# A change to a kernel

A Trainium2 kernel in Tile for eight cores. Each change is traced through the code before it is run; then its result is given, and at the end why.

## The inputs

From the reference program:

~~~python
kernel_name = 'mk_prb_d2_jaxref_r8_9daaf6'
~~~

The reference program's inputs, by name, type and shape, before any split over the cores:

~~~text
L0_attn_encodings: bfloat16 [8, 512, 128]
L0_attn_attn_w: bfloat16 [384, 128]
L0_attn_attn_b: bfloat16 [384]
L0_attn_out_w: bfloat16 [128, 128]
L0_attn_out_b: bfloat16 [128]
L0_ffn_w_fc: bfloat16 [512, 128]
L0_ffn_b_fc: bfloat16 [512]
L0_ffn_w_proj: bfloat16 [128, 512]
L0_ffn_b_proj: bfloat16 [128]
L1_attn_Wq: bfloat16 [128, 128]
L1_attn_Wkv: bfloat16 [256, 128]
L1_attn_Wo: bfloat16 [128, 128]
L1_ffn_Wg: bfloat16 [8, 128, 512]
L1_ffn_Wu: bfloat16 [8, 128, 512]
L1_ffn_Wd: bfloat16 [8, 512, 128]
~~~

## The kernel

This version passes the check below.

~~~python
import ml_dtypes
import numpy as np
import concourse.tile as tile
from concourse import mybir
F32 = mybir.dt.float32
BF16 = mybir.dt.bfloat16
I32 = mybir.dt.int32
AF = mybir.ActivationFunctionType
ALU = mybir.AluOpType
AX = mybir.AxisListType
P = 128
T = 4
H = 16
NE = 8
FT = 4
SCALE = 8.0 ** -0.5
LN_EPS = 1e-5
DEN_EPS = 1e-8
EXP_SET = "natural_log_exp_and_others"
GROUP = [list(range(8))]
MB = 3
def input_shard_spec():
    return {"L0_attn_encodings": (("core_a", "core_b", "hbm"), None, None)}
def _consts():
    ident = np.eye(P, dtype=np.float32)
    p = np.arange(P)
    mask = np.zeros((P, 4, P), np.float32)
    for j in range(4):
        mask[(p // 8) % 4 == j, j, :] = 1.0
    return np.concatenate([ident, mask.reshape(P, 4 * P)], axis=1).astype(ml_dtypes.bfloat16)
def kernel(tc, ins, outs):
    nc = tc.nc
    out = outs[0]
    x_in = ins["L0_attn_encodings"]
    cst_d = nc.inline_tensor(_consts(), name="kconsts")
    import contextlib
    with contextlib.ExitStack() as ctx:
        cp = ctx.enter_context(tc.sbuf_pool(name="cp", bufs=1))
        wk = ctx.enter_context(tc.sbuf_pool(name="wk", bufs=4))
        pp = ctx.enter_context(tc.sbuf_pool(name="pp", bufs=7))
        ps_s = ctx.enter_context(tc.psum_pool(name="ps_s", bufs=2))
        ps_v = ctx.enter_context(tc.psum_pool(name="ps_v", bufs=1))
        ps_m = ctx.enter_context(tc.psum_pool(name="ps_m", bufs=MB))
        ctx.enter_context(tc.manual_schedule())
        def ct(name, shape, dt=BF16):
            return cp.tile(shape, dt, name=name)
        xb = ct("xb", [P, T, P])
        nc.sync.dma_start(out=xb[:], in_=x_in[0].rearrange("(t p) d -> p t d", p=P))
        w0 = ct("w0", [P, 4, P])
        nc.sync.dma_start(out=w0[:, 0:3, :], in_=ins["L0_attn_attn_w"].rearrange("(c p) i -> p c i", p=P))
        cst = ct("cst", [P, 5 * P])
        nc.sync.dma_start(out=cst[:], in_=cst_d[:, :])
        ident = cst[:, 0:P]
        mask3 = cst[:, P:].rearrange("p (j q) -> p j q", j=4)
        brow = ct("brow", [1, 9 * P])
        def row(name):
            return ins[name].rearrange("(o n) -> o n", o=1)
        nc.sync.dma_start(out=brow[:, 0 : 3 * P], in_=row("L0_attn_attn_b"))
        wfc = ct("wfc", [P, T, P])
        nc.sync.dma_start(out=wfc[:], in_=ins["L0_ffn_w_fc"].rearrange("(t p) d -> p t d", p=P))
        nc.sync.dma_start(out=brow[:, 3 * P : 7 * P], in_=row("L0_ffn_b_fc"))
        wpj = ct("wpj", [P, 4 * P])
        nc.sync.dma_start(out=wpj[:], in_=ins["L0_ffn_w_proj"][:, :])
        nc.sync.dma_start(out=w0[:, 3, :], in_=ins["L0_attn_out_w"][:, :])
        nc.sync.dma_start(out=brow[:, 7 * P : 8 * P], in_=row("L0_ffn_b_proj"))
        nc.sync.dma_start(out=brow[:, 8 * P :], in_=row("L0_attn_out_b"))
        w1 = ct("w1", [P, 4, P])
        nc.sync.dma_start(out=w1[:, 0, :], in_=ins["L1_attn_Wq"][:, :])
        nc.sync.dma_start(out=w1[:, 1:3, :], in_=ins["L1_attn_Wkv"].rearrange("(c p) d -> p c d", p=P))
        nc.sync.dma_start(out=w1[:, 3, :], in_=ins["L1_attn_Wo"][:, :])
        wg = ct("wg", [P, NE, FT * P])
        wu = ct("wu", [P, NE, FT * P])
        wd = ct("wd", [P, NE, FT, P])
        nc.sync.dma_start(out=wu[:], in_=ins["L1_ffn_Wu"].rearrange("e d f -> d e f"))
        nc.sync.dma_start(out=wg[:], in_=ins["L1_ffn_Wg"].rearrange("e d f -> d e f"))
        nc.sync.dma_start(out=wd[:], in_=ins["L1_ffn_Wd"].rearrange("e (p c) d -> p e c d", c=FT))
        nc.scalar.preload_act_table_set(EXP_SET)
        epst = ct("epst", [P, 1], F32)
        nc.vector.memset(epst[:], LN_EPS)
        ones = ct("ones", [P, 4 * P])
        nc.vector.memset(ones[:], 1.0)
        one1 = ones[0:1, 0:P]
        held = [0]
        def mtile(name, dt=F32):
            held[0] += 1
            assert held[0] <= MB, name
            return ps_m.tile([P, 512 if dt == F32 else 1024], dt, name=name, tag="m")
        def mfree():
            held[0] -= 1
        def room(k=1):
            return held[0] + k <= MB
        bg = []
        def add(prio, gen):
            bg.append([prio, len(bg), gen])
            bg.sort(key=lambda g: (g[0], g[1]))
        def slot(width=3):
            for g in list(bg[:width]):
                try:
                    next(g[2])
                except StopIteration:
                    bg.remove(g)
        def drain(pred):
            n = 0
            while not pred():
                slot(4)
                n += 1
                assert n < 2000
        done = set()
        def transposes(pt, srcs):
            for i, s in enumerate(srcs):
                nc.tensor.transpose(pt[:, i * P : (i + 1) * P], s, ident)
        def quant_scale(src3, nb, nm):
            am = wk.tile([P, nb], F32, name=f"am_{nm}", tag="am", bufs=4)
            nc.vector.tensor_reduce(am[:], src3, axis=AX.X, op=ALU.max, apply_absolute_value=True)
            yield
            nc.vector.tensor_scalar(am[:], am[:], 2.0**-126, None, op0=ALU.max)
            ai = am[:].bitcast(I32)
            yield
            nc.vector.tensor_scalar(ai, ai, 0x7F800000, None, op0=ALU.bitwise_and)
            yield
            mg = wk.tile([P, nb], F32, name=f"mg_{nm}", tag="mg", bufs=4)
            nc.vector.tensor_scalar(mg[:], am[:], 1.5 * 2.0**20, None, op0=ALU.mult)
            yield
            return mg
        def quant(dst3, src3, nb, nm, e1, e2):
            mg = yield from quant_scale(src3, nb, nm)
            mb = mg[:].unsqueeze(2).broadcast_to([P, nb, 32])
            tmp = wk.tile([P, nb, 32], F32, name=f"qt_{nm}", tag="qt", bufs=4)
            e1.tensor_tensor(tmp[:], src3, mb, op=ALU.add)
            yield
            e2.tensor_tensor(dst3, tmp[:], mb, op=ALU.subtract)
            yield
        def b32(ap):
            return ap.rearrange("p (b k) -> p b k", k=32)
        def flat(t3):
            return t3[:].rearrange("p c d -> p (c d)")
        def bn(src, mv, nm):
            st = wk.tile([P, 6], F32, name=f"st_{nm}", tag="st", bufs=4)
            nc.vector.bn_stats(st[:], src)
            nc.vector.bn_aggr(mv, st[:])
        w0T = ct("w0T", [P, 4, P])
        w1T = ct("w1T", [P, 4, P])
        wTs = [w0T, w1T]
        xnT = [ct(f"xnT{l}", [P, T * P]) for l in range(2)]
        kT = [ct(f"kT{l}", [P, T * P]) for l in range(2)]
        qm = [ct(f"qm{l}", [P, T, 4 * P]) for l in range(2)]
        va = [ct(f"va{l}", [P, T, H * 9]) for l in range(2)]
        for l in range(2):
            nc.gpsimd.memset(va[l][:], 1.0)
        xn = ct("xn", [P, T, P], F32)
        xnb = ct("xnb", [P, T, P])
        xq = ct("xq", [P, T * P])
        xqT = ct("xqT", [P, T * P])
        wfq = ct("wfq", [P, T, P])
        wfT = ct("wfT", [P, T * P])
        wpq = ct("wpq", [P, 4 * P])
        wpT = ct("wpT", [P, 4, P])
        hg = ct("hg", [P, T, 512], F32)
        xres = ct("xres", [P, T, P], F32)
        x1 = ct("x1", [P, T, P], F32)
        y1 = ct("y1", [P, T, P], F32)
        rec = ct("rec", [P, 2, T, H], F32)
        qb = brow[0:1, 0 : 3 * P].rearrange("o (h c d) -> o c h d", h=H, c=3)
        def mm_k(l, t, n):
            pk = mtile(f"pk{l}_{t}")
            sl = slice(t * P, (t + n) * P)
            if l == 0:
                nc.tensor.matmul(pk[:, 0 : n * P], bq2[0:1, P : 2 * P], ones[0:1, 0 : n * P], start=True, stop=False)
            nc.tensor.matmul(pk[:, 0 : n * P], wTs[l][:, 1, :], xnT[l][:, sl], start=l == 1, stop=True)
            return pk
        def mm_q(l, t, n):
            pq = mtile(f"pq{l}_{t}")
            sl = slice(t * P, (t + n) * P)
            if l == 0:
                nc.tensor.matmul(pq[:, 0 : n * P], bq2[0:1, 0:P], ones[0:1, 0 : n * P], start=True, stop=False)
            nc.tensor.matmul(pq[:, 0 : n * P], wTs[l][:, 0, :], xnT[l][:, sl], start=l == 1, stop=True)
            return pq
        def mm_v(l, t, n):
            pv = mtile(f"pvv{l}_{t}")
            for i in range(n):
                o = pv[:, i * P : (i + 1) * P]
                if l == 0:
                    nc.tensor.matmul(o, one1, bq2[0:1, 2 * P :], start=True, stop=False)
                nc.tensor.matmul(o, xnT[l][:, (t + i) * P : (t + i + 1) * P], wTs[l][:, 2, :], start=l == 1, stop=True)
            return pv
        def ev_k(l, t, n, pk, eng):
            dst = kT[l][:, t * P : (t + n) * P]
            eng(dst, pk[:, 0 : n * P])
            mfree()
        def ev_q(l, t, pq, i):
            pqb = pq[:, i * P : (i + 1) * P].unsqueeze(1).broadcast_to([P, 4, P])
            nc.vector.tensor_tensor(qm[l][:, t + i, :].rearrange("p (j q) -> p j q", j=4), pqb, mask3, op=ALU.mult)
        def ev_v(l, t, n, pv, eng):
            o = va[l][:, t : t + n, :].rearrange("p t (h e) -> p (t h) e", e=9)[:, :, 0:8]
            eng(o, pv[:, 0 : n * P].rearrange("p (th e) -> p th e", e=8))
            mfree()
        dve_copy = nc.vector.tensor_copy
        act_copy = nc.scalar.copy
        bq2 = ct("bq2", [1, 3 * P])
        mv0 = ct("mv0", [P, T, 2], F32)
        rs0 = ct("rs0", [P, T], F32)
        nc.gpsimd.tensor_copy(bq2[:].rearrange("o (c h d) -> o c h d", c=3, h=H), qb)
        pw = mtile("pw0", BF16)
        transposes(pw, [w0[:, c, :] for c in range(3)])
        bn(xb[:, 0, :], mv0[:, 0, :], "x0")
        nc.scalar.activation(rs0[:, 0:1], mv0[:, 0:1, 1], AF.Ln, bias=epst[:])
        nc.scalar.activation(rs0[:, 0:1], rs0[:, 0:1], AF.Exp, scale=-0.5)
        for t in range(1, T):
            bn(xb[:, t, :], mv0[:, t, :], f"x{t}")
        nc.scalar.activation(rs0[:, 1:], mv0[:, 1:, 1], AF.Ln, bias=epst[:])
        nc.scalar.activation(rs0[:, 1:], rs0[:, 1:], AF.Exp, scale=-0.5)
        nc.scalar.copy(w0T[:, 0:3, :].rearrange("p c (h d) -> p c h d", h=H), pw[:, 0 : 3 * P].rearrange("p (h c d) -> p c h d", h=H, c=3))
        mfree()
        def ln0(dst, t):
            nc.vector.tensor_scalar(dst[:, t, :], xb[:, t, :], mv0[:, t, 0:1], rs0[:, t : t + 1], op0=ALU.subtract, op1=ALU.mult)
        ln0(xnb, 0)
        px = mtile("px0", BF16)
        transposes(px, [xnb[:, 0, :]])
        act_copy(xnT[0][:, 0:P], px[:, 0:P])
        mfree()
        ln0(xnb, 1)
        q0, k0 = mm_q(0, 0, 1), mm_k(0, 0, 1)
        ev_q(0, 0, q0, 0)
        mfree()
        ev_k(0, 0, 1, k0, act_copy)
        v0 = mm_v(0, 0, 1)
        ev_v(0, 0, 1, v0, act_copy)
        def g_qkv0(t, n):
            for i in range(n):
                if t + i > 1:
                    ln0(xnb, t + i)
            yield
            while not room():
                yield
            px = mtile(f"px{t}", BF16)
            transposes(px, [xnb[:, t + i, :] for i in range(n)])
            yield
            dve_copy(xnT[0][:, t * P : (t + n) * P], px[:, 0 : n * P])
            mfree()
            yield
            while not room(2):
                yield
            pq, pk = mm_q(0, t, n), mm_k(0, t, n)
            yield
            for i in range(n):
                ev_q(0, t, pq, i)
                yield
            mfree()
            ev_k(0, t, n, pk, dve_copy)
            done.add(("qk0", t))
            yield
            while not room():
                yield
            pv = mm_v(0, t, n)
            yield
            ev_v(0, t, n, pv, dve_copy)
            for i in range(n):
                done.add(("qkv0", t + i))
        def g_xq():
            for t in range(T):
                ln0(xn, t)
                yield
            yield from quant(b32(xq[:]), b32(flat(xn)), 16, "xq", nc.vector, nc.vector)
            while not room():
                yield
            px = mtile("pxq", BF16)
            transposes(px, [xq[:, t * P : (t + 1) * P] for t in range(T)])
            yield
            dve_copy(xqT[:], px[:, 0 : 4 * P])
            mfree()
            done.add("xq")
        def g_wf():
            yield from quant(b32(flat(wfq)), b32(flat(wfc)), 16, "wf", nc.gpsimd, nc.gpsimd)
            yield
            while not room():
                yield
            px = mtile("pwf", BF16)
            transposes(px, [wfq[:, c, :] for c in range(4)])
            yield
            dve_copy(wfT[:], px[:, 0 : 4 * P])
            mfree()
            done.add("wf")
        def g_res():
            while not room():
                yield
            pb = mtile("pb")
            nc.tensor.matmul(pb[:, 0:P], one1, brow[0:1, 7 * P : 8 * P], start=True, stop=False)
            nc.tensor.matmul(pb[:, 0:P], one1, brow[0:1, 8 * P :], start=False, stop=True)
            yield
            bbc = ct("bbc", [P, P], F32)
            dve_copy(bbc[:], pb[:, 0:P])
            mfree()
            yield
            for t in range(T):
                nc.gpsimd.tensor_tensor(xres[:, t, :], xb[:, t, :], bbc[:], op=ALU.add)
                yield
            done.add("res")
        def g_wT(src, dst, key):
            while not room():
                yield
            px = mtile(f"p{key}", BF16)
            transposes(px, src)
            yield
            dve_copy(dst, px[:, 0 : len(src) * P])
            mfree()
            done.add(key)
        def g_wp():
            yield from quant(b32(wpq[:]), b32(wpj[:]), 16, "wp", nc.gpsimd, nc.gpsimd)
            yield
            yield from g_wT([wpq[:, c * P : (c + 1) * P] for c in range(4)], flat(wpT), "wp")
        def g_ffn(t):
            hq = wk.tile([P, 512], BF16, name=f"hq{t}", tag="hq")
            yield from quant(b32(hq[:]), b32(hg[:, t, :]), 16, f"h{t}", nc.vector, nc.vector)
            while not (room() and "wp" in done and "res" in done):
                yield
            px = mtile(f"phT{t}", BF16)
            transposes(px, [hq[:, c * P : (c + 1) * P] for c in range(4)])
            yield
            hT = wk.tile([P, 512], BF16, name=f"hT{t}", tag="hT")
            dve_copy(hT[:], px[:, 0 : 4 * P])
            mfree()
            yield
            while not room():
                yield
            pj = mtile(f"pj{t}")
            for c in range(4):
                nc.tensor.matmul(pj[:, 0:P], hT[:, c * P : (c + 1) * P], wpT[:, c, :], start=(c == 0), stop=(c == 3))
            yield
            nc.vector.tensor_tensor(xres[:, t, :], pj[:, 0:P], xres[:, t, :], op=ALU.add)
            mfree()
            done.add(("ffn", t))
        pvt = {}
        def norm(l, t):
            pv = pvt.pop((l, t))
            p9 = pv[:, 0 : H * 9].rearrange("p (h e) -> p h e", e=9)
            rsl = rec[:, l, t, :]
            if l == 1:
                dsl = wk.tile([P, H], F32, name=f"den{t}", tag="den")
                nc.vector.tensor_copy(dsl[:], p9[:, :, 8])
                nc.vector.scalar_tensor_tensor(dsl[:], dsl[:], DEN_EPS, dsl[:], op0=ALU.mult, op1=ALU.add)
                nc.vector.reciprocal(rsl, dsl[:])
            else:
                nc.vector.reciprocal(rsl, p9[:, :, 8])
            o = wk.tile([P, P], BF16, name=f"ao{l}_{t}", tag="ao")
            nc.vector.tensor_tensor(o[:].rearrange("p (h e) -> p h e", e=8), p9[:, :, 0:8], rsl.unsqueeze(2).broadcast_to([P, H, 8]), op=ALU.mult)
            return o
        def g_chain(l, t, o):
            while not room():
                yield
            px = mtile(f"poT{l}{t}", BF16)
            transposes(px, [o[:]])
            yield
            oT = wk.tile([P, P], BF16, name=f"aoT{l}_{t}", tag="aoT")
            dve_copy(oT[:], px[:, 0:P])
            mfree()
            yield
            while not (room() and ("ow" if l == 0 else "w1") in done and (l == 1 or ("ffn", t) in done)):
                yield
            pa = mtile(f"pa{l}{t}")
            nc.tensor.matmul(pa[:, 0:P], oT[:], wTs[l][:, 3, :], start=True, stop=True)
            yield
            if l == 1:
                nc.vector.tensor_tensor(y1[:, t, :], pa[:, 0:P], x1[:, t, :], op=ALU.add)
                mfree()
                done.add(("y1", t))
                return
            nc.vector.tensor_tensor(x1[:, t, :], pa[:, 0:P], xres[:, t, :], op=ALU.add)
            mfree()
            mv = wk.tile([P, 2], F32, name=f"mv1_{t}", tag="mv1")
            bn(x1[:, t, :], mv[:], f"y{t}")
            yield
            rs = wk.tile([P, 1], F32, name=f"rs1_{t}", tag="rs1")
            nc.scalar.activation(rs[:], mv[:, 1:2], AF.Ln, bias=epst[:])
            yield
            nc.scalar.activation(rs[:], rs[:], AF.Exp, scale=-0.5)
            yield
            xn1 = wk.tile([P, P], BF16, name=f"xn1_{t}", tag="xn1")
            nc.vector.tensor_scalar(xn1[:], x1[:, t, :], mv[:, 0:1], rs[:], op0=ALU.subtract, op1=ALU.mult)
            yield
            while not (room() and "w1" in done):
                yield
            px = mtile(f"px1{t}", BF16)
            transposes(px, [xn1[:]])
            yield
            dve_copy(xnT[1][:, t * P : (t + 1) * P], px[:, 0:P])
            mfree()
            done.add(("xn1T", t))
            yield
            while not room(2):
                yield
            pq, pk = mm_q(1, t, 1), mm_k(1, t, 1)
            yield
            ev_q(1, t, pq, 0)
            mfree()
            ev_k(1, t, 1, pk, dve_copy)
            done.add(("qk1", t))
            yield
            while not room():
                yield
            pv = mm_v(1, t, 1)
            yield
            ev_v(1, t, 1, pv, dve_copy)
            done.add(("qkv1", t))
            for u in PRE:
                add(30 + t, g_upre(t, u))
        upre = {}
        PRE = (1, 3)
        def mm_gate(dst, w, e, t):
            we = w[:, e, :].rearrange("p (f c) -> p c f", c=FT)
            xt = xnT[1][:, t * P : (t + 1) * P]
            for c in range(FT):
                nc.tensor.matmul(dst[:, c * P : (c + 1) * P], we[:, c, :], xt, start=True, stop=True)
        def g_upre(t, u):
            up = ct(f"upre{t}_{u}", [P, 2, 512])
            for ii in range(2):
                while not room():
                    yield
                pu = mtile(f"pu{t}_{u}_{ii}")
                mm_gate(pu, wu, 2 * u + ii, t)
                yield
                dve_copy(up[:, ii, :], pu[:])
                mfree()
                yield
            upre[(t, u)] = up
        units = []
        for l in range(2):
            for t in range(T):
                for n, kt in enumerate([t] + list(range(t))):
                    for u in range(2):
                        units.append((l, t, kt, u))
        def qk(unit):
            l, t, kt, u = unit
            drain(lambda: (l, t) == (0, 0) or (f"qk{l}", t) in done or (f"qkv{l}", t) in done)
            sc = ps_s.tile([P, 2, 512], F32, name=f"sc{l}_{t}_{kt}_{u}", tag="sc")
            for ii in range(2):
                r = slice(32 * (2 * u + ii), 32 * (2 * u + ii) + 32)
                nc.tensor.matmul(sc[:, ii, :], kT[l][r, kt * P : (kt + 1) * P], qm[l][r, t, :], start=True, stop=True)
            return sc
        left = {}
        for un in units:
            left[un[:2]] = left.get(un[:2], 0) + 1
        def pv_mm(unit, pe):
            l, t, kt, u = unit
            drain(lambda: (l, t) == (0, 0) or (f"qkv{l}", t) in done)
            first = (l, t) not in pvt
            if first:
                pvt[(l, t)] = ps_v.tile([P, 512], F32, name=f"pv{l}_{t}", tag="pv")
            pv = pvt[(l, t)]
            left[(l, t)] -= 1
            for ii in range(2):
                for j in range(4):
                    h = 4 * (2 * u + ii) + j
                    nc.tensor.matmul(pv[:, h * 9 : h * 9 + 9], pe[:, ii, j * P : (j + 1) * P], va[l][:, kt, h * 9 : h * 9 + 9], start=first, stop=left[(l, t)] == 0 and ii == 1 and j == 3, skip_group_check=True)
                    first = False
            if left[(l, t)] == 0:
                o = norm(l, t)
                add(t if l == 0 else 20 + t, g_chain(l, t, o))
        add(10, g_qkv0(1, 1))
        add(11, g_xq())
        add(12, g_wf())
        add(13, g_qkv0(2, 2))
        add(14, g_wT([w0[:, 3, :]], w0T[:, 3, :], "ow"))
        add(15, g_wp())
        add(15, g_res())
        add(16, g_wT([w1[:, c, :] for c in range(4)], flat(w1T), "w1"))
        def gelu_phase():
            drain(lambda: "xq" in done and "wf" in done and held[0] == 0)
            for t in range(T):
                pf = ps_m.tile([P, 512], F32, name=f"pf{t}", tag="m")
                nc.tensor.matmul(pf[:], one1, brow[0:1, 3 * P : 7 * P], start=True, stop=False)
                nc.tensor.matmul(pf[:], xqT[:, t * P : (t + 1) * P], wfT[:], start=False, stop=True)
                nc.scalar.activation(hg[:, t, :], pf[:], AF.Gelu)
                add(17, g_ffn(t))
            nc.scalar.preload_act_table_set(EXP_SET)
        pend = []
        nxt = qk(units[0])
        for n, un in enumerate(units):
            if un == (0, 2, 2, 0):
                gelu_phase()
            sc = nxt
            if n + 1 < len(units):
                nxt = qk(units[n + 1])
            l, t, kt, u = un
            pe = pp.tile([P, 2, 512], BF16, name=f"pe{l}_{t}_{kt}_{u}", tag="pe")
            nc.scalar.activation(pe[:], sc[:], AF.Exp, scale=SCALE)
            age = 1
            if kt == t:
                pe3 = pe[:].rearrange("p a (j q) -> p (a j) q", q=P)
                nc.gpsimd.affine_select(pe3, pe3, pattern=[[0, 8], [1, P]], compare_op=ALU.is_ge, fill=0.0, base=0, channel_multiplier=-1)
                age = 3
            slot()
            pend.append((n + age, un, pe))
            for p in [p for p in pend if p[0] <= n]:
                pend.remove(p)
                pv_mm(p[1], p[2])
            slot()
        every = [ct(f"ev{t}", [P, 8, P]) for t in range(T)]
        outv = out.rearrange("r (t p) d -> t p r d", p=P)
        munits = [(t, u) for t in range(T) for u in range(NE // 2)]
        def gate(unit):
            t, u = unit
            drain(lambda: ("xn1T", t) in done)
            gp = ps_s.tile([P, 2, 512], F32, name=f"gp{t}_{u}", tag="sc")
            for ii in range(2):
                mm_gate(gp[:, ii, :], wg, 2 * u + ii, t)
            return gp
        pys = {}
        def down(unit, hh):
            t, u = unit
            if t not in pys:
                pys[t] = ps_v.tile([P, 512], F32, name=f"py{t}", tag="pv")
            py = pys[t]
            for ii in range(2):
                e = 2 * u + ii
                for c in range(FT):
                    nc.tensor.matmul(py[:, 0:P], hh[:, ii, c * P : (c + 1) * P], wd[:, e, c, :], start=(e == 0 and c == 0), stop=(e == NE - 1 and c == FT - 1))
            if u == NE // 2 - 1:
                drain(lambda: ("y1", t) in done)
                ob = wk.tile([P, P], BF16, name=f"ob{t}", tag="ob", bufs=4)
                nc.vector.tensor_tensor(ob[:], py[:, 0:P], y1[:, t, :], op=ALU.add)
                with tc.collective(replica_groups=GROUP, shared_outs=[every[t][:]], sems=1) as cc:
                    (recv,) = cc.sems
                    cc.remote_dma_broadcast_einops(every[t][:], ob[:], remote_sem=recv, repeat="R p f -> S p R f")
                    cc.wait_inc(recv, 16, acquire=[every[t][:]])
                nc.sync.dma_start(out=outv[t], in_=every[t][:])
        for p in list(pend):
            slot()
            pv_mm(p[1], p[2])
        nxt = gate(munits[0])
        prev = None
        for n, un in enumerate(munits):
            t, u = un
            gp = nxt
            sg = wk.tile([P, 2, 512], BF16, name=f"sg{t}_{u}", tag="sg", bufs=3)
            nc.scalar.activation(sg[:], gp[:], AF.Silu)
            if n + 1 < len(munits):
                nxt = gate(munits[n + 1])
            slot()
            hh = wk.tile([P, 2, 512], BF16, name=f"hh{t}_{u}", tag="hh", bufs=3)
            if u in PRE:
                drain(lambda: (t, u) in upre)
                nc.vector.tensor_tensor(flat(hh), flat(sg), flat(upre[(t, u)]), op=ALU.mult)
            else:
                for ii in range(2):
                    drain(lambda: room())
                    up = mtile(f"up{t}_{u}_{ii}")
                    mm_gate(up, wu, 2 * u + ii, t)
                    nc.vector.tensor_tensor(hh[:, ii, :], sg[:, ii, :], up[:], op=ALU.mult)
                    mfree()
            if prev is not None:
                down(*prev)
            slot()
            prev = (un, hh)
        down(*prev)
        assert not bg, bg
~~~

## The check

Each version is built for the chip and then run in the instruction-level simulator with its race detector on. The run must end, and the outputs must be finite and agree with the reference within bounds. A version can fail by a data race, a semaphore race, a deadlock, NaN or inf, wrong values, a read of memory that it has not written, or a refusal by the build. The simulator fills memory that was never written with NaN and refuses most reads of bytes that still belong to an earlier tile. Tile gives a tile its slot at its first write; tiles of one tag take their slots in the order in which the code first writes them, while other ready work may be reordered; a deadlock over slots is found when the kernel is built.

## Change 1, to the kernel above

~~~diff
--- before.py
+++ after.py
@@ -41,7 +41,6 @@
         ps_s = ctx.enter_context(tc.psum_pool(name="ps_s", bufs=2))
         ps_v = ctx.enter_context(tc.psum_pool(name="ps_v", bufs=1))
         ps_m = ctx.enter_context(tc.psum_pool(name="ps_m", bufs=MB))
-        ctx.enter_context(tc.manual_schedule())
         def ct(name, shape, dt=BF16):
             return cp.tile(shape, dt, name=name)
         xb = ct("xb", [P, T, P])
@@ -80,31 +79,18 @@
         ones = ct("ones", [P, 4 * P])
         nc.vector.memset(ones[:], 1.0)
         one1 = ones[0:1, 0:P]
-        held = [0]
         def mtile(name, dt=F32):
-            held[0] += 1
-            assert held[0] <= MB, name
             return ps_m.tile([P, 512 if dt == F32 else 1024], dt, name=name, tag="m")
         def mfree():
-            held[0] -= 1
+            pass
         def room(k=1):
-            return held[0] + k <= MB
-        bg = []
-        def add(prio, gen):
-            bg.append([prio, len(bg), gen])
-            bg.sort(key=lambda g: (g[0], g[1]))
-        def slot(width=3):
-            for g in list(bg[:width]):
-                try:
-                    next(g[2])
-                except StopIteration:
-                    bg.remove(g)
-        def drain(pred):
-            n = 0
-            while not pred():
-                slot(4)
-                n += 1
-                assert n < 2000
+            return True
+        def run(gen):
+            for _ in gen:
+                pass
+        def after(inst, *before):
+            for o in before:
+                tc.add_manual_dep(inst.ins, o.ins.name, mybir.DependencyInfo(mybir.DependencyClass.NoSync, mybir.DependencyReason.DATA), reason="order")
         done = set()
         def transposes(pt, srcs):
             for i, s in enumerate(srcs):
@@ -230,16 +216,12 @@
                 if t + i > 1:
                     ln0(xnb, t + i)
             yield
-            while not room():
-                yield
             px = mtile(f"px{t}", BF16)
             transposes(px, [xnb[:, t + i, :] for i in range(n)])
             yield
             dve_copy(xnT[0][:, t * P : (t + n) * P], px[:, 0 : n * P])
             mfree()
             yield
-            while not room(2):
-                yield
             pq, pk = mm_q(0, t, n), mm_k(0, t, n)
             yield
             for i in range(n):
@@ -249,8 +231,6 @@
             ev_k(0, t, n, pk, dve_copy)
             done.add(("qk0", t))
             yield
-            while not room():
-                yield
             pv = mm_v(0, t, n)
             yield
             ev_v(0, t, n, pv, dve_copy)
@@ -261,8 +241,6 @@
                 ln0(xn, t)
                 yield
             yield from quant(b32(xq[:]), b32(flat(xn)), 16, "xq", nc.vector, nc.vector)
-            while not room():
-                yield
             px = mtile("pxq", BF16)
             transposes(px, [xq[:, t * P : (t + 1) * P] for t in range(T)])
             yield
@@ -272,8 +250,6 @@
         def g_wf():
             yield from quant(b32(flat(wfq)), b32(flat(wfc)), 16, "wf", nc.gpsimd, nc.gpsimd)
             yield
-            while not room():
-                yield
             px = mtile("pwf", BF16)
             transposes(px, [wfq[:, c, :] for c in range(4)])
             yield
@@ -281,8 +257,6 @@
             mfree()
             done.add("wf")
         def g_res():
-            while not room():
-                yield
             pb = mtile("pb")
             nc.tensor.matmul(pb[:, 0:P], one1, brow[0:1, 7 * P : 8 * P], start=True, stop=False)
             nc.tensor.matmul(pb[:, 0:P], one1, brow[0:1, 8 * P :], start=False, stop=True)
@@ -296,8 +270,6 @@
                 yield
             done.add("res")
         def g_wT(src, dst, key):
-            while not room():
-                yield
             px = mtile(f"p{key}", BF16)
             transposes(px, src)
             yield
@@ -311,8 +283,6 @@
         def g_ffn(t):
             hq = wk.tile([P, 512], BF16, name=f"hq{t}", tag="hq")
             yield from quant(b32(hq[:]), b32(hg[:, t, :]), 16, f"h{t}", nc.vector, nc.vector)
-            while not (room() and "wp" in done and "res" in done):
-                yield
             px = mtile(f"phT{t}", BF16)
             transposes(px, [hq[:, c * P : (c + 1) * P] for c in range(4)])
             yield
@@ -320,8 +290,6 @@
             dve_copy(hT[:], px[:, 0 : 4 * P])
             mfree()
             yield
-            while not room():
-                yield
             pj = mtile(f"pj{t}")
             for c in range(4):
                 nc.tensor.matmul(pj[:, 0:P], hT[:, c * P : (c + 1) * P], wpT[:, c, :], start=(c == 0), stop=(c == 3))
@@ -345,8 +313,6 @@
             nc.vector.tensor_tensor(o[:].rearrange("p (h e) -> p h e", e=8), p9[:, :, 0:8], rsl.unsqueeze(2).broadcast_to([P, H, 8]), op=ALU.mult)
             return o
         def g_chain(l, t, o):
-            while not room():
-                yield
             px = mtile(f"poT{l}{t}", BF16)
             transposes(px, [o[:]])
             yield
@@ -354,8 +320,6 @@
             dve_copy(oT[:], px[:, 0:P])
             mfree()
             yield
-            while not (room() and ("ow" if l == 0 else "w1") in done and (l == 1 or ("ffn", t) in done)):
-                yield
             pa = mtile(f"pa{l}{t}")
             nc.tensor.matmul(pa[:, 0:P], oT[:], wTs[l][:, 3, :], start=True, stop=True)
             yield
@@ -377,8 +341,6 @@
             xn1 = wk.tile([P, P], BF16, name=f"xn1_{t}", tag="xn1")
             nc.vector.tensor_scalar(xn1[:], x1[:, t, :], mv[:, 0:1], rs[:], op0=ALU.subtract, op1=ALU.mult)
             yield
-            while not (room() and "w1" in done):
-                yield
             px = mtile(f"px1{t}", BF16)
             transposes(px, [xn1[:]])
             yield
@@ -386,8 +348,6 @@
             mfree()
             done.add(("xn1T", t))
             yield
-            while not room(2):
-                yield
             pq, pk = mm_q(1, t, 1), mm_k(1, t, 1)
             yield
             ev_q(1, t, pq, 0)
@@ -395,14 +355,10 @@
             ev_k(1, t, 1, pk, dve_copy)
             done.add(("qk1", t))
             yield
-            while not room():
-                yield
             pv = mm_v(1, t, 1)
             yield
             ev_v(1, t, 1, pv, dve_copy)
             done.add(("qkv1", t))
-            for u in PRE:
-                add(30 + t, g_upre(t, u))
         upre = {}
         PRE = (1, 3)
         def mm_gate(dst, w, e, t):
@@ -413,8 +369,6 @@
         def g_upre(t, u):
             up = ct(f"upre{t}_{u}", [P, 2, 512])
             for ii in range(2):
-                while not room():
-                    yield
                 pu = mtile(f"pu{t}_{u}_{ii}")
                 mm_gate(pu, wu, 2 * u + ii, t)
                 yield
@@ -430,7 +384,6 @@
                         units.append((l, t, kt, u))
         def qk(unit):
             l, t, kt, u = unit
-            drain(lambda: (l, t) == (0, 0) or (f"qk{l}", t) in done or (f"qkv{l}", t) in done)
             sc = ps_s.tile([P, 2, 512], F32, name=f"sc{l}_{t}_{kt}_{u}", tag="sc")
             for ii in range(2):
                 r = slice(32 * (2 * u + ii), 32 * (2 * u + ii) + 32)
@@ -441,7 +394,6 @@
             left[un[:2]] = left.get(un[:2], 0) + 1
         def pv_mm(unit, pe):
             l, t, kt, u = unit
-            drain(lambda: (l, t) == (0, 0) or (f"qkv{l}", t) in done)
             first = (l, t) not in pvt
             if first:
                 pvt[(l, t)] = ps_v.tile([P, 512], F32, name=f"pv{l}_{t}", tag="pv")
@@ -454,52 +406,65 @@
                     first = False
             if left[(l, t)] == 0:
                 o = norm(l, t)
-                add(t if l == 0 else 20 + t, g_chain(l, t, o))
-        add(10, g_qkv0(1, 1))
-        add(11, g_xq())
-        add(12, g_wf())
-        add(13, g_qkv0(2, 2))
-        add(14, g_wT([w0[:, 3, :]], w0T[:, 3, :], "ow"))
-        add(15, g_wp())
-        add(15, g_res())
-        add(16, g_wT([w1[:, c, :] for c in range(4)], flat(w1T), "w1"))
+                run(g_chain(l, t, o))
+        run(g_qkv0(1, 1))
+        run(g_xq())
+        run(g_wf())
+        run(g_qkv0(2, 1))
         def gelu_phase():
-            drain(lambda: "xq" in done and "wf" in done and held[0] == 0)
+            gl = []
             for t in range(T):
-                pf = ps_m.tile([P, 512], F32, name=f"pf{t}", tag="m")
+                pf = mtile(f"pf{t}")
                 nc.tensor.matmul(pf[:], one1, brow[0:1, 3 * P : 7 * P], start=True, stop=False)
                 nc.tensor.matmul(pf[:], xqT[:, t * P : (t + 1) * P], wfT[:], start=False, stop=True)
-                nc.scalar.activation(hg[:, t, :], pf[:], AF.Gelu)
-                add(17, g_ffn(t))
-            nc.scalar.preload_act_table_set(EXP_SET)
+                gl.append(nc.scalar.activation(hg[:, t, :], pf[:], AF.Gelu))
+                after(gl[-1], gl[-2] if t else last_act[0])
+            pre = nc.scalar.preload_act_table_set(EXP_SET)
+            after(pre, gl[-1])
+            phase[0] = pre
+        hooks = {
+            6: [gelu_phase, g_wT([w0[:, 3, :]], w0T[:, 3, :], "ow"), g_res(), g_wp(), g_ffn(0)],
+            7: [g_qkv0(3, 1)],
+            9: [g_ffn(1), g_wT([w1[:, c, :] for c in range(4)], flat(w1T), "w1")],
+            12: [g_ffn(2)],
+            15: [g_ffn(3)],
+            24: [g_upre(0, PRE[0])],
+            25: [g_upre(0, PRE[1])],
+            28: [g_upre(1, PRE[0])],
+            29: [g_upre(1, PRE[1])],
+            33: [g_upre(2, PRE[0])],
+            34: [g_upre(2, PRE[1])],
+            36: [g_upre(3, PRE[0])],
+            37: [g_upre(3, PRE[1])],
+        }
+        phase, last_act = [None], [None]
         pend = []
         nxt = qk(units[0])
         for n, un in enumerate(units):
-            if un == (0, 2, 2, 0):
-                gelu_phase()
+            for hk in hooks.get(n, []):
+                if callable(hk):
+                    hk()
+                else:
+                    run(hk)
             sc = nxt
             if n + 1 < len(units):
                 nxt = qk(units[n + 1])
             l, t, kt, u = un
             pe = pp.tile([P, 2, 512], BF16, name=f"pe{l}_{t}_{kt}_{u}", tag="pe")
-            nc.scalar.activation(pe[:], sc[:], AF.Exp, scale=SCALE)
-            age = 1
+            last_act[0] = nc.scalar.activation(pe[:], sc[:], AF.Exp, scale=SCALE)
+            if phase[0] is not None:
+                after(last_act[0], phase[0])
             if kt == t:
                 pe3 = pe[:].rearrange("p a (j q) -> p (a j) q", q=P)
                 nc.gpsimd.affine_select(pe3, pe3, pattern=[[0, 8], [1, P]], compare_op=ALU.is_ge, fill=0.0, base=0, channel_multiplier=-1)
-                age = 3
-            slot()
-            pend.append((n + age, un, pe))
-            for p in [p for p in pend if p[0] <= n]:
-                pend.remove(p)
-                pv_mm(p[1], p[2])
-            slot()
+            for p in pend:
+                pv_mm(*p)
+            pend = [(un, pe)]
         every = [ct(f"ev{t}", [P, 8, P]) for t in range(T)]
         outv = out.rearrange("r (t p) d -> t p r d", p=P)
         munits = [(t, u) for t in range(T) for u in range(NE // 2)]
         def gate(unit):
             t, u = unit
-            drain(lambda: ("xn1T", t) in done)
             gp = ps_s.tile([P, 2, 512], F32, name=f"gp{t}_{u}", tag="sc")
             for ii in range(2):
                 mm_gate(gp[:, ii, :], wg, 2 * u + ii, t)
@@ -515,7 +480,6 @@
                 for c in range(FT):
                     nc.tensor.matmul(py[:, 0:P], hh[:, ii, c * P : (c + 1) * P], wd[:, e, c, :], start=(e == 0 and c == 0), stop=(e == NE - 1 and c == FT - 1))
             if u == NE // 2 - 1:
-                drain(lambda: ("y1", t) in done)
                 ob = wk.tile([P, P], BF16, name=f"ob{t}", tag="ob", bufs=4)
                 nc.vector.tensor_tensor(ob[:], py[:, 0:P], y1[:, t, :], op=ALU.add)
                 with tc.collective(replica_groups=GROUP, shared_outs=[every[t][:]], sems=1) as cc:
@@ -523,33 +487,28 @@
                     cc.remote_dma_broadcast_einops(every[t][:], ob[:], remote_sem=recv, repeat="R p f -> S p R f")
                     cc.wait_inc(recv, 16, acquire=[every[t][:]])
                 nc.sync.dma_start(out=outv[t], in_=every[t][:])
-        for p in list(pend):
-            slot()
-            pv_mm(p[1], p[2])
+        for p in pend:
+            pv_mm(*p)
         nxt = gate(munits[0])
         prev = None
         for n, un in enumerate(munits):
             t, u = un
             gp = nxt
             sg = wk.tile([P, 2, 512], BF16, name=f"sg{t}_{u}", tag="sg", bufs=3)
-            nc.scalar.activation(sg[:], gp[:], AF.Silu)
+            sl = nc.scalar.activation(sg[:], gp[:], AF.Silu)
+            after(sl, last_act[0])
             if n + 1 < len(munits):
                 nxt = gate(munits[n + 1])
-            slot()
             hh = wk.tile([P, 2, 512], BF16, name=f"hh{t}_{u}", tag="hh", bufs=3)
             if u in PRE:
-                drain(lambda: (t, u) in upre)
                 nc.vector.tensor_tensor(flat(hh), flat(sg), flat(upre[(t, u)]), op=ALU.mult)
             else:
                 for ii in range(2):
-                    drain(lambda: room())
                     up = mtile(f"up{t}_{u}_{ii}")
                     mm_gate(up, wu, 2 * u + ii, t)
                     nc.vector.tensor_tensor(hh[:, ii, :], sg[:, ii, :], up[:], op=ALU.mult)
                     mfree()
             if prev is not None:
                 down(*prev)
-            slot()
             prev = (un, hh)
         down(*prev)
-        assert not bg, bg
~~~

### Trace

1. Hunks in order, without judgement.
 - `tc.manual_schedule()` goes, so Tile orders ready work itself.
 - `held`, `bg`, `add`, `slot` and `drain` go. `mfree` becomes `pass`, `room` returns True, and `run` and `after` are new. This touches tag "m" of `ps_m` (3 slots).
 - The `while not room()` loops go in `g_qkv0`, `g_xq`, `g_wf`, `g_res`, `g_wT` and `g_upre`.
 - `g_ffn` loses its wait on "wp" and "res". `g_chain` loses its waits on "ow", "w1" and `("ffn", t)`, and no longer adds `g_upre`.
 - `qk` and `pv_mm` lose their `drain` calls. `pv_mm` now ends with `run(g_chain(l, t, o))`.
 - `g_qkv0(2, 2)` splits into `g_qkv0(2, 1)` before the loop and `g_qkv0(3, 1)` in a hook. `ow`, `res`, `wp`, `w1`, the ffns and the upres move to `hooks`.
 - `gelu_phase` takes its tile through `mtile` and adds NoSync edges among ACT instructions.
 - The pv delay becomes one unit for every tile, diagonal ones too. `gate`, `down` and the MoE loop lose their drains, and `after(sl, last_act[0])` is new.

2. PSUM space: "sc" holds 2 slots of [P,2,512] F32, 4 KiB each, so 4 banks. "pv" holds 1 bank and "m" 3 banks. The total is 8 of 8 and does not change.

3. Can tag "m" lock up without the counter? In `g_qkv0`, `pq` and `pk` are written together, their readers `ev_q` and `ev_k` come next, and only then comes `pv`. At most two tiles are open before a reader appears in the code. The main `mm_q`, `mm_k`, `mm_v` sequence has the same shape. First writes follow code order, so each slot has a releaser already written. This closes.

4. Tag "sc": `qk(units[n + 1])` is written before the exp of unit n. Two slots hold units n and n+1, and the slot of n-1 was released by its exp in the previous trip. Tag "pv": `pv0_1` is first written at n=3, after `norm(0, 0)` has read `pv0_0`. Both close.

5. Unit numbering. For l=0: t=0 has units 0 and 1; t=1 has 2 to 5; t=2 has 6 to 11; t=3 has 12 to 19. For l=1: 20 and 21; 22 to 25; 26 to 31; 32 to 39. `qk(units[6])` is written at n=5 and needs `qk0` of t=2, which `run(g_qkv0(2, 1))` wrote before the loop. `qk(units[12])` is written at n=11 and needs t=3, written by hook 7. These producers precede their reads.

6. When does each `g_chain` run? Each trip does `for p in pend: pv_mm(*p)` and then `pend = [(un, pe)]`.
 - At n=0, `pend` is empty.
 - At n=1, unit 0 is processed and `left[(0, 0)]` goes from 2 to 1.
 - At n=2, unit 1 is processed and `left[(0, 0)]` reaches 0. `norm(0, 0)` runs, then `run(g_chain(0, 0, o))`.
 - `run` is `for _ in gen: pass`, so the whole body is written at n=2, with nothing between its yields.

7. What does that body read at n=2? Its first product is `nc.tensor.matmul(pa[:, 0:P], oT[:], wTs[l][:, 3, :], ...)`, reading `w0T[:, 3, :]`. The writers of `w0T` so far: `nc.scalar.copy(w0T[:, 0:3, :]...)` covers chunks 0 to 2 only. Chunk 3 is written by `g_wT([w0[:, 3, :]], w0T[:, 3, :], "ow")`, which is an entry of `hooks[6]`. Making the generator object while building the dict emits nothing; its body is executed by `run(hk)` at n=6. At n=2 no instruction writing those 256 bytes per partition exists.

8. Could the scheduler move the later write ahead of the read? Tile derives dependencies from its access history: the hook 6 copy comes after the matmul in the code, so it becomes a write-after-read that must follow. No edge puts it earlier. The old line `while not (room() and ("ow" if l == 0 else "w1") in done and ...)` held the chain back, and it has been removed without a substitute in `pv_mm`.

9. The next read: `nc.vector.tensor_tensor(x1[:, t, :], pa[:, 0:P], xres[:, t, :], op=ALU.add)` with t=0. `xres` is written by `g_res` (hook 6) and updated by `g_ffn(0)` (hook 6). At n=2 nothing has written `xres` at all, so the tile has not even had a first write to give it a slot.

10. Further down the same body, `transposes(px, [xn1[:]])` feeds `xnT[1]`, and `mm_q(1, 0, 1)` reads `wTs[1][:, 0, :]`, that is `w1T`. Its only writer is the "w1" entry in `hooks[9]`. This is a third unwritten operand at n=2.

11. A middle trip: chain (0, 1) runs at n=6, when unit 5 is processed. Hook 6 has run by then, so `w0T[:, 3, :]` and `xres[:, 1, :]` exist, but `g_ffn(1)` is at hook 9, so x1 would miss its feed-forward term, and `w1T` is still unwritten. Chain (0, 2) runs at n=12, after hooks 9 and 12, so its inputs exist. Chain (0, 3) runs at n=20, after hook 15, and is sound. Only the first two chains come too early.

12. Remaining places. `after` builds NoSync edges on ACT only, each from an already written instruction. VectorE and ScalarE queues are strict FIFO by the Trainium skill's page on TensorE, and all these edges point backward, so they form no cycle. Hooks 24 to 37 read `xnT[1]` of t=0 to 3 after their chains. `y1` of t=3 comes from chain (1, 3), run by the last `pv_mm` before the MoE loop. No operand changes engine class.

13. Weighing: the early chain (0, 0) is certain in any schedule, because program order itself puts the reads ahead of every writer. The earliest faulty operand is `w0T[:, 3, :]` in a TensorE matmul, followed by `xres` and `w1T`. NaN would spread from there, but the read of unwritten bytes is the earlier event, and the missing ffn term of t=1 ranks below both. The forecast is a stop on a read of memory never written, with a builder complaint over the slotless `xres` as the lesser possibility.

Verdict before the run: it reads memory that it has not written, or goes out of bounds (chance of passing: 2 in 100).

### Result

The version read memory that it had not written, or went out of bounds.

~~~text
concourse.bass_interp.WorkerFailure: Worker process crashed during simulation: 1 (exit code 1), 2 (exit code 1), 3 (exit code 1), 4 (exit code 1), 5 (exit code 1), 6 (exit code 1), 7 (exit code 1), 8 (exit code 1)
Worker 1 raised RuntimeError: Attempt to read data for sbuf tensor w0T_143 (id: 18) accessed memory that's uninitialized
(The other workers' errors are in this exception's `raised`, and on stderr.)
~~~

## Trying a fix

Step 7 found this fault: `w0T_143` (id 18), which worker 1 reports, is `w0T`, likely chunk 3 of it. Steps 9 to 11 name the rest. Chains (0, 0) and (0, 1) have to follow `g_ffn(1)` and "w1", so both belong at the end of `hooks[9]`.

~~~diff
--- before.py
+++ after.py
@@ -407,5 +407,8 @@
             if left[(l, t)] == 0:
                 o = norm(l, t)
-                run(g_chain(l, t, o))
+                if l == 0 and t < 2:
+                    hooks[9].append(g_chain(l, t, o))
+                else:
+                    run(g_chain(l, t, o))
         run(g_qkv0(1, 1))
         run(g_xq())
~~~

At n=9 both chains follow the writers of chunk 3, `xres`, both ffn terms and `w1T`, and precede `qk(units[20])` at n=19. Two "ao" tiles of four wait; "m" still holds at most two open tiles, and `norm` still frees "pv" at once. The remaining risk is a fault hidden so far: free scheduling of the pv matmuls that share one bank and one start flag, or of the collectives. It weighs moderately. Chance of passing: 80 in 100.

The patched version passed the check.

The run confirms that chains (0, 0) and (0, 1), written at the end of `hooks[9]`, are enough; the patched version was not run on a chip. The patch cures the fault and keeps the scheduling by Tile. "Chains (0, 0) and (0, 1) have to follow `g_ffn(1)`" is false for chain (0, 0): it needs `g_ffn(0)`. With "w1" moved to `hooks[6]` it could be written at n=6, a place the patch gives up.

## Why change 1 failed

Tile takes dependencies from the order of accesses in the code, so a writer traced later can only become a write-after-read and cannot feed the earlier matmul. That is how Tile works; neither the code nor the message states it.

Before the change, `g_chain` yielded until "ow", "w1" and `("ffn", t)` were in `done`.

A chip would be harmed too: it has no weights in those bytes when the matmul reads them, and nothing in the code would order the copy first (not run).

The trace in hindsight. Steps 6 and 7 decided it, and both hold. The message puts the stop at `w0T` and so ends the doubt in step 13 about a builder complaint over `xres`: the build went through. The further faults of steps 9 to 11, unwritten `xres` and `w1T` and the missing ffn term for t=1, are reported by no message shown. The patched version has none of them by the code: both early chains are traced at n=9, after `g_ffn(1)` and the "w1" entry.

To carry over. When cooperative generators with `done` waits are replaced by immediate calls, work out for each removed wait the trip at which the consumer is now traced and the trip at which its producer's body really runs; building the generator object emits nothing.
